# Attention phase: rescheduled layer-norm statistics, x loads, low-half flips and softmax-sum inversion across slots

A Trainium2 kernel in raw Bass, reviewed for correctness before it was run.

## The reference

~~~python
import numpy as np
import jax
import jax.numpy as jnp
def _softmax(x, axis=-1):
    return jax.nn.softmax(x, axis=axis)
def _gelu(x):
    return jax.nn.gelu(x, approximate=True)
def _silu(x):
    return jax.nn.silu(x)
def _sigmoid(x):
    return jax.nn.sigmoid(x)
def _layernorm(x, axis=-1, eps=1e-05):
    m = jnp.mean(x, axis=axis, keepdims=True)
    v = jnp.var(x, axis=axis, keepdims=True)
    return (x - m) / jnp.sqrt(v + eps)
def _scatter_add(tgt, idx, src, axis=0):
    return tgt.at[idx].add(src)
def _segment_sum(src, seg, n):
    return jax.ops.segment_sum(src, seg, n)
kernel_name = 'mk_xattn_seq_d1_seqx_r4_59430a'
def setup_inputs(seed: int=0):
    np.random.seed(seed)
    _w = jnp.asarray
    def _rec_inputs():
        import jax
        import jax.numpy as jnp
        _rk = jax.random.key(seed)
        x = -0.0002928 + 1 * jax.random.normal(jax.random.fold_in(_rk, 1), (32, 128, 512), jnp.float32)
        _lenS = 128 - jax.random.randint(jax.random.fold_in(_rk, 7), (32,), 0, max(1, 128 // 4) + 1, jnp.int32)
        _lenS2 = 128 - jax.random.randint(jax.random.fold_in(_rk, 8), (32,), 0, max(1, 128 // 4) + 1, jnp.int32)
        _ctx_2048P = jax.random.normal(jax.random.fold_in(_rk, 11), (32, 16, 512), jnp.float32)
        _ctx_2048c = jax.random.dirichlet(jax.random.fold_in(_rk, 511), 0.3 * jnp.ones((16,), jnp.float32), (32, 128))
        _ctx_2048t = jnp.einsum('bsk,bkd->bsd', _ctx_2048c, _ctx_2048P)
        _ctx_2048t = _ctx_2048t * jax.lax.rsqrt(jnp.mean(jnp.square(_ctx_2048t)) + 1e-12) * 0.953939
        ctx_2048 = -1.39393e-06 + 0.999914 * (_ctx_2048t + 0.3 * jax.random.normal(jax.random.fold_in(_rk, 611), (32, 128, 512), jnp.float32))
        _validS = jnp.arange(128)[None, :] < _lenS[:, None]
        _validS2 = jnp.arange(128)[None, :] < _lenS2[:, None]
        _causal = jnp.tril(jnp.ones((128, 128), dtype=bool))
        mask_1x1xSxS2_fc1 = jnp.where(jnp.broadcast_to(_validS2[0:1, None, None, :], (1, 1, 128, 128)), 1.0, 0.0).astype(jnp.float32)
        mask_Bx1xSxS2_ff1 = jnp.where(jnp.ones((32, 1, 128, 128), dtype=bool), 1.0, 0.0).astype(jnp.float32)
        return (x, ctx_2048, mask_1x1xSxS2_fc1, mask_Bx1xSxS2_ff1)
    x, ctx_2048, mask_1x1xSxS2_fc1, mask_Bx1xSxS2_ff1 = _rec_inputs()
    def _L0_xattn_setup():
        import jax, jax.numpy as jnp
        import numpy as np
        H = 512
        NH = 16
        HD = H // NH
        EPS = 1e-05
        def gelu(x):
            return 0.5 * x * (1.0 + jnp.tanh(0.7978845608028654 * x * (1.0 + 0.044715 * x * x)))
        def layernorm(x, scale, bias):
            m = jnp.mean(x, axis=-1, keepdims=True)
            v = jnp.mean(jnp.square(x - m), axis=-1, keepdims=True)
            return (x - m) * jax.lax.rsqrt(v + EPS) * scale + bias
        def split_heads(x):
            b, s, _ = x.shape
            return x.reshape(b, s, NH, HD).transpose(0, 2, 1, 3)
        def merge_heads(x):
            b, nh, s, hd = x.shape
            return x.transpose(0, 2, 1, 3).reshape(b, s, nh * hd)
        def attention(q, k, v, mask):
            scores = jnp.einsum('bhqd,bhkd->bhqk', q, k) / jnp.sqrt(jnp.float32(HD))
            scores = scores * mask - 10000.0 * (1.0 - mask)
            probs = jax.nn.softmax(scores, axis=-1)
            return jnp.einsum('bhqk,bhkd->bhqd', probs, v)
        key = jax.random.key(seed)
        ks = jax.random.split(key, 16)
        b, s, t = (2, 256, 256)
        w = lambda k, i, o: jax.random.normal(k, (i, o), jnp.float32) * 0.02
        inp = {'hidden_states': jax.random.normal(ks[0], (b, s, H), jnp.float32), 'encoder_states': jax.random.normal(ks[1], (b, t, H), jnp.float32), 'ltor_mask': jnp.tril(jnp.ones((1, 1, s, s), jnp.float32)), 'cross_mask': jnp.ones((b, 1, s, t), jnp.float32), 'ln1_s': jnp.ones((H,), jnp.float32), 'ln1_b': jnp.zeros((H,), jnp.float32), 'w_qkv': w(ks[2], H, 3 * H), 'b_qkv': jnp.zeros((3 * H,), jnp.float32), 'w_ao': w(ks[3], H, H), 'b_ao': jnp.zeros((H,), jnp.float32), 'ln2_s': jnp.ones((H,), jnp.float32), 'ln2_b': jnp.zeros((H,), jnp.float32), 'w_q': w(ks[4], H, H), 'b_q': jnp.zeros((H,), jnp.float32), 'w_kv': w(ks[5], H, 2 * H), 'b_kv': jnp.zeros((2 * H,), jnp.float32), 'w_co': w(ks[6], H, H), 'b_co': jnp.zeros((H,), jnp.float32), 'ln3_s': jnp.ones((H,), jnp.float32), 'ln3_b': jnp.zeros((H,), jnp.float32), 'w1': w(ks[7], H, 4 * H), 'b1': jnp.zeros((4 * H,), jnp.float32), 'w2': w(ks[8], 4 * H, H), 'b2': jnp.zeros((H,), jnp.float32)}
        return inp
    _L0_xattn_all = _L0_xattn_setup()
    _L0_xattn_in = {k: v for k, v in _L0_xattn_all.items() if k in ('ln1_s', 'ln1_b', 'w_qkv', 'b_qkv', 'w_ao', 'b_ao', 'ln2_s', 'ln2_b', 'w_q', 'b_q', 'w_kv', 'b_kv', 'w_co', 'b_co', 'ln3_s', 'ln3_b', 'w1', 'b1', 'w2', 'b2')}
    del _L0_xattn_all
    return {'x': x, 'ctx_2048': ctx_2048, 'mask_1x1xSxS2_fc1': mask_1x1xSxS2_fc1, 'mask_Bx1xSxS2_ff1': mask_Bx1xSxS2_ff1, 'L0_xattn_ln1_s': _L0_xattn_in['ln1_s'], 'L0_xattn_ln1_b': _L0_xattn_in['ln1_b'], 'L0_xattn_w_qkv': _L0_xattn_in['w_qkv'], 'L0_xattn_b_qkv': _L0_xattn_in['b_qkv'], 'L0_xattn_w_ao': _L0_xattn_in['w_ao'], 'L0_xattn_b_ao': _L0_xattn_in['b_ao'], 'L0_xattn_ln2_s': _L0_xattn_in['ln2_s'], 'L0_xattn_ln2_b': _L0_xattn_in['ln2_b'], 'L0_xattn_w_q': _L0_xattn_in['w_q'], 'L0_xattn_b_q': _L0_xattn_in['b_q'], 'L0_xattn_w_kv': _L0_xattn_in['w_kv'], 'L0_xattn_b_kv': _L0_xattn_in['b_kv'], 'L0_xattn_w_co': _L0_xattn_in['w_co'], 'L0_xattn_b_co': _L0_xattn_in['b_co'], 'L0_xattn_ln3_s': _L0_xattn_in['ln3_s'], 'L0_xattn_ln3_b': _L0_xattn_in['ln3_b'], 'L0_xattn_w1': _L0_xattn_in['w1'], 'L0_xattn_b1': _L0_xattn_in['b1'], 'L0_xattn_w2': _L0_xattn_in['w2'], 'L0_xattn_b2': _L0_xattn_in['b2']}
def reference(x, ctx_2048, mask_1x1xSxS2_fc1, mask_Bx1xSxS2_ff1, L0_xattn_ln1_s, L0_xattn_ln1_b, L0_xattn_w_qkv, L0_xattn_b_qkv, L0_xattn_w_ao, L0_xattn_b_ao, L0_xattn_ln2_s, L0_xattn_ln2_b, L0_xattn_w_q, L0_xattn_b_q, L0_xattn_w_kv, L0_xattn_b_kv, L0_xattn_w_co, L0_xattn_b_co, L0_xattn_ln3_s, L0_xattn_ln3_b, L0_xattn_w1, L0_xattn_b1, L0_xattn_w2, L0_xattn_b2):
    import jax
    import jax.numpy as jnp
    def _L0_xattn_ref(hidden_states, encoder_states, ltor_mask, cross_mask, ln1_s, ln1_b, w_qkv, b_qkv, w_ao, b_ao, ln2_s, ln2_b, w_q, b_q, w_kv, b_kv, w_co, b_co, ln3_s, ln3_b, w1, b1, w2, b2):
        import jax, jax.numpy as jnp
        import numpy as np
        H = 512
        NH = 16
        HD = H // NH
        EPS = 1e-05
        def gelu(x):
            return 0.5 * x * (1.0 + jnp.tanh(0.7978845608028654 * x * (1.0 + 0.044715 * x * x)))
        def layernorm(x, scale, bias):
            m = jnp.mean(x, axis=-1, keepdims=True)
            v = jnp.mean(jnp.square(x - m), axis=-1, keepdims=True)
            return (x - m) * jax.lax.rsqrt(v + EPS) * scale + bias
        def split_heads(x):
            b, s, _ = x.shape
            return x.reshape(b, s, NH, HD).transpose(0, 2, 1, 3)
        def merge_heads(x):
            b, nh, s, hd = x.shape
            return x.transpose(0, 2, 1, 3).reshape(b, s, nh * hd)
        def attention(q, k, v, mask):
            scores = jnp.einsum('bhqd,bhkd->bhqk', q, k) / jnp.sqrt(jnp.float32(HD))
            scores = scores * mask - 10000.0 * (1.0 - mask)
            probs = jax.nn.softmax(scores, axis=-1)
            return jnp.einsum('bhqk,bhkd->bhqd', probs, v)
        ln_out = layernorm(hidden_states, ln1_s, ln1_b)
        qkv = ln_out @ w_qkv + b_qkv
        q, k, v = jnp.split(qkv, 3, axis=-1)
        ctx = merge_heads(attention(split_heads(q), split_heads(k), split_heads(v), ltor_mask))
        attn_out = ctx @ w_ao + b_ao
        x = hidden_states + attn_out
        ln_out = layernorm(x, ln2_s, ln2_b)
        q = ln_out @ w_q + b_q
        kv = encoder_states @ w_kv + b_kv
        k, v = jnp.split(kv, 2, axis=-1)
        ctx = merge_heads(attention(split_heads(q), split_heads(k), split_heads(v), cross_mask))
        cross_out = ctx @ w_co + b_co
        x = x + cross_out
        ln_out = layernorm(x, ln3_s, ln3_b)
        mlp_out = gelu(ln_out @ w1 + b1) @ w2 + b2
        return x + mlp_out
    x = _L0_xattn_ref(x, ctx_2048, mask_1x1xSxS2_fc1, mask_Bx1xSxS2_ff1, L0_xattn_ln1_s, L0_xattn_ln1_b, L0_xattn_w_qkv, L0_xattn_b_qkv, L0_xattn_w_ao, L0_xattn_b_ao, L0_xattn_ln2_s, L0_xattn_ln2_b, L0_xattn_w_q, L0_xattn_b_q, L0_xattn_w_kv, L0_xattn_b_kv, L0_xattn_w_co, L0_xattn_b_co, L0_xattn_ln3_s, L0_xattn_ln3_b, L0_xattn_w1, L0_xattn_b1, L0_xattn_w2, L0_xattn_b2)
    return x
_drawn_inputs = setup_inputs
def setup_inputs(seed=0):
    import zlib
    import numpy as np
    out = dict(_drawn_inputs(seed))
    spreads = {'L0_xattn_ln1_s': (1.0, 0.6),
     'L0_xattn_ln1_b': (0.0, 0.403),
     'L0_xattn_b_qkv': (0.0, 0.1),
     'L0_xattn_b_ao': (0.0, 0.1),
     'L0_xattn_ln2_s': (1.0, 0.6),
     'L0_xattn_ln2_b': (0.0, 0.8),
     'L0_xattn_b_q': (0.0, 2.0),
     'L0_xattn_b_kv': (0.0, 0.1),
     'L0_xattn_b_co': (0.0, 0.1),
     'L0_xattn_ln3_s': (1.0, 0.2),
     'L0_xattn_ln3_b': (0.0, 0.325),
     'L0_xattn_b1': (0.0, 0.1),
     'L0_xattn_b2': (0.0, 0.1)}
    factors = {'L0_xattn_w_q': 7.061}
    for name, (base, spread) in spreads.items():
        noise = np.random.default_rng([zlib.crc32(name.encode()), seed]).standard_normal(out[name].shape)
        drawn = base * np.exp(spread * noise) if base else spread * noise
        out[name] = jnp.asarray(drawn.astype(out[name].dtype))
    for name, factor in factors.items():
        out[name] = (out[name] * factor).astype(out[name].dtype)
    return out
~~~

## The kernel before

This version passed the check below.

Parts that the change does not touch are left out, as marked.

~~~python
import math
from contextlib import ExitStack
import concourse.bass as bass
from concourse import mybir
from concourse.alu_op_type import AluOpType as ALU
ACT = mybir.ActivationFunctionType
F32 = mybir.dt.float32
F32R = mybir.dt.float32r
F16 = mybir.dt.float16
BF16 = mybir.dt.bfloat16
AX_X = mybir.AxisListType.X
P = 128
NH = 16
HD = 32
HQ = P // HD
EPS = 1e-5
MASKED = 10000.0
I32 = mybir.dt.int32
TOP = 2.0 ** 14
EXPONENT = 0x7F800000
TINY = 2.0 ** -100
LEAST = 3.0e38
HI, LO = 0, 1
PASSES = ((LO, HI), (HI, LO), (HI, HI))
# ... lines 25 to 40 left out
def xattn_layer(nc, a, out):
    B, S, H = a["x"].shape
    KC = H // P
    F = a["w1"].shape[1]
    FC = F // P
    GB = 2
    NG = B // GB
    NS = KC * GB
    MB = 4
    NM = B // MB
    SCALE = 1.0 / math.sqrt(HD)
    assert S == P and NH * HD == H and KC == 4 and NG == 16 and NM >= 2
    with ExitStack() as top:
        def sem(name):
            return top.enter_context(nc.semaphore(name))
        def sb(name, shape, dt=F32, where=top):
            each = 64 // mybir.dt.size(dt)
            room = -(-math.prod(shape[1:]) // each) * each
            place = where.enter_context(nc.sbuf_tensor(name, [shape[0], room], dt))
# ... lines 60 to 64 left out
        def ps(name, shape, dt=F32, where=top):
            return where.enter_context(nc.psum_tensor(name, shape, dt))
        x1_dram = nc.dram_tensor("x_after_self", (B, S, H), F32, kind="Internal").ap()
        x2_dram = nc.dram_tensor("x_after_cross", (B, S, H), F32, kind="Internal").ap()
# ... lines 69 to 74 left out
        CONSTANTS = 8
        SELF, CROSS, UP, DOWN = range(4)
        WK, WQ, WV, WO = range(4)
# ... lines 78 to 83 left out
        U = len(units[0])
        assert all(len(u) == U for u in units)
        w16 = [sb("w16_0", [P, U, 2, KC, H], F16)]
        with nc.sbuf_tensor("raw_wt", [P, U, KC, H], F32) as place:
            raw_wt = place
        w16 += [sb(f"w16_{i}", [P, U, 2, KC, H], F16) for i in (1, 2)]
        HOME = (0, 1, 2, 0)
# ... lines 91 to 93 left out
        with nc.sbuf_tensor("qk", [P, 2, KC, GB * P], F32) as place:
            q_t, k_t = place[:, 0], place[:, 1]
        mlp_xT = sb("mlp_xT", [P, 2, KC, MB * P], F16)
        W_AT = (0, 5, 11, 12)
# ... lines 98 to 103 left out
        BK, BQ, BO, BR = range(4)
# ... lines 105 to 116 left out
        most_dram = nc.dram_tensor("most_of_partitions", (P, 6), F32, kind="Internal").ap()
        scale_step, scales_ready, norm_scaled = sem("scale_step"), sem("scales_ready"), sem("norm_scaled")
        KQ_SELF, VO_SELF, W_CROSS, X_CROSS, W_MLP, X_MLP = range(1, 7)
# ... lines 120 to 135 left out
        PIECES = [(u, c) for u in range(U) for c in range(KC)]
        MLP_PIECES = [(st, u, c) for u in range(U) for st in (UP, DOWN) for c in range(KC)]
        AHEAD = 3 * KC
        w_stage = sb("w_stage", [P, 2, H])
        LOOK_CROSS, LOOK_ENC, SPLIT_CROSS, LOOK_MLP, SPLIT_MLP = 0, 16, 48, 64, 96
# ... lines 141 to 159 left out
        res_in = [sem(f"res_in{b}") for b in range(GB)]
        stored = [sem(f"stored{b}") for b in range(GB)]
        names = ("sc_done pt_done pv_done k_done q_done v_done o_done xT_done encT_done cT_done exp_done pT_copied "
                 "k_copied q_copied v_copied xTh_done encTh_done cTh_done scaled mask_begun masked  inverted normal "
                 "xTl_done encTl_done cTl_done stats_done aggr_done "
                 "rstd_done spread_out stats_seen xn_done centred eps_added y_done mask_ready res_ready")
        s = {name: sem(name) for name in names.split()}
        def attention(st):
# ... lines 168 to 185 left out
            pT = buf("pT", [P, KC, HQ, P])
            cT = buf("cT", [P, GB, 2, KC, P], F16)
            stat = buf("stat", [P, GB, 6])
            mv = buf("mv", [P, GB, 2])
            rstd = buf("rstd", [P, GB, 1])
            cv = buf("cv", [P, 2, KC, P], F16)
            bv = buf("bv", [P, KC])
            bv16 = buf("bv16", [P, 2, KC], F16)
            all_most = buf("all_most", [P, P * 6])
            ps_s = ps("a_ps_s", [P, HQ, KC, P], F32, st)
            ps_t = ps("a_ps_t", [P, HQ, P], F32, st)
            ps_c = ps("a_ps_c", [P, KC, P], F32, st)
            ps_q = ps("a_ps_q", [P, KC, P], F32, st)
            ps_v = [x[:].rearrange("p c t -> p (c t)") for x in (ps_c, ps_q)]
            ps_r = ps_v[1]
            ps_o = ps("a_ps_o", [P, KC, P], F32, st)
            gN = 2 * NG
            CTX = (2.0 ** -20, 2.0 ** -24)
            ROOT = math.sqrt(H) * 1.001
            def crosses(g):
                return (g.offset if isinstance(g, Looped) else g) >= NG
            def leads(g):
                return isinstance(g, int) and g >= gN
            def norms_ahead(g):
                return not isinstance(g, int) or g + 2 <= gN + 1
            def flips(g, n, nxt, last):
                if not nxt:
                    at_end = {(gN - 1, 4): (gN, 0), (gN - 1, 5): (gN, 1), (gN, 0): (gN + 1, 0), (gN, 1): (gN + 1, 1)}
                    return [("x", *at_end[g, n])] if last and (g, n) in at_end else []
                if not crosses(g + 1):
                    return [("x", g + 1, n - 2)] if not last and n in (2, 3) else []
                if opens(g + 1):
                    return [("x", g + 1, n - 2), ("enc", g + 1, n - 2)] if last and n in (2, 3) else []
                if last:
                    return [("enc", g + 1, 0)] if n == 2 else []
                return {0: [("x", g + 1, 0)], 2: [("x", g + 1, 1)], 3: [("enc", g + 1, 1)]}.get(n, [])
            def opens(g):
                return isinstance(g, int) and g in (0, NG)
            def x_cols(g, h, b):
                if leads(g):
                    k = (g - gN) * GB + b
                    return mlp_xT[:, h, :, k * P:(k + 1) * P]
                return xT[:, h, :, b * P:(b + 1) * P]
            def weights(g, h):
                return w16[crosses(g)][:, :, h]
            def lag(g, n, by):
                return (g, n - by) if n >= by else (g - 1, n - by + NS)
            def slot_no(g, n):
                return g * NS + n + 1
            def run(engine, slot):
                for n in range(2, NS):
                    slot(-1, n, False, False, True)
                for n in range(NS):
                    slot(0, n, True, False, True)
                for n in range(NS):
                    slot(1, n, True, True, True)
                with engine.Fori(0, NG - 8) as i:
                    g = Looped(i, 1, 2)
                    for n in range(NS):
                        slot(g, n, True, True, True)
                for g in range(NG - 6, NG + 2):
                    for n in range(NS):
                        slot(g, n, True, True, True)
                with engine.Fori(0, NG - 8) as i:
                    g = Looped(i, 1, NG + 2)
                    for n in range(NS):
                        slot(g, n, True, True, True)
                for g in range(gN - 6, gN - 1):
                    for n in range(NS):
                        slot(g, n, True, True, True)
                for n in range(NS):
                    slot(gN - 1, n, True, True, False)
                for n in range(NS):
                    slot(gN, n, False, True, False)
            def split_here(g, n):
                return [(u, c) for u in slot_splits.get((g, n), ()) for c in range(KC)] if isinstance(g, int) else []
            def visit(g, n):
                if isinstance(g, Looped):
                    if n % 2 == 0:
                        first = NG + 2 if crosses(g) else 2
                        k = (g - first) * KC + n // 2
                        return ("look mlp", k + LOOK_MLP, k) if crosses(g) else ("look enc", k + LOOK_ENC, k)
                    return None
                if 0 <= g * NS + n + 1 < 16:
                    return "look cross", LOOK_CROSS + g * NS + n + 1, g * NS + n + 1
                for kind, first, number, start in (("split cross", SPLIT_CROSS, 16, NG - 5),
                                                   ("split mlp", SPLIT_MLP, AHEAD, gN - 5)):
                    k = (g - start) * KC + n // 2
                    if n % 2 == 0 and 0 <= k < number:
                        return kind, first + k, k
                return None
            def visited(g, n):
                if n > 0:
                    return visit(g, n - 1)
                return visit(g - 1, NS - 1) if isinstance(g, int) else None
            def parity(k):
                return (k.offset if isinstance(k, Looped) else k) % 2
# ... lines 283 to 288 left out
            SPREAD = (range(0, 2), range(2, 5))
            SPREAD_AT = {(-1, 3): 0, (-1, 5): 1}
            def known(g, least):
                return not isinstance(g, int) or g >= least
            with nc.Block() as block:
                @block.sync
                def _(sp):
                    def row(g, b):
                        r = (g - gN if leads(g) else g - NG if crosses(g) else g) * GB + b
                        return r if isinstance(r, int) else bass.ds(at(r), 1)
                    def load_x(g, b):
                        if known(g, 1):
                            sp.wait_ge(s["centred"], at(g * GB - GB + b + 1))
# ... lines 302 to 317 left out
                    def store(g, b):
                        sp.wait_ge(s["y_done"], at(g * GB + b + 1))
                        dst = x2_dram if crosses(g) else x1_dram
                        sp.dma_start(dst[row(g, b)], y_t[:, b]).then_inc(stored[b], 16)
                    def pass_piece(g, n):
                        if visit(g, n) is None:
                            return
                        kind, no, k = visit(g, n)
                        if isinstance(no, Looped) or no >= 2:
                            sp.wait_ge(stage_used, at(no - 1))
                        if kind == "look enc":
                            src = a["ctx"][bass.ds(at(k), 1)]
                        elif kind == "look mlp":
                            flat = (a["w1"].rearrange("(p r) f -> p (r f)", p=P) if n < KC else
                                    a["w2"].rearrange("(p r) f -> p (r f)", p=P))
# ... lines 333 to 338 left out
                    def slot(g, n, cur, prev, nxt):
                        if n == 0 and isinstance(g, int) and g in (NG - 2, gN - 2):
                            sp.wait_ge(s["xn_done"], (g + 2) * GB)
                            load_norm(sp, CROSS if g == NG - 2 else UP)
                        if isinstance(g, int) and g in (NG - 6, gN - 6):
                            again = g == gN - 6
                            if n == 2:
                                sp.wait_ge(most_done, 3 + 3 * again)
                                if again:
                                    sp.wait_ge(most_shared, 16)
                                sp.dma_start(most_dram, most[:]).then_inc(most_out, 16)
                            if n == 3:
                                sp.wait_ge(most_out, 16 + 16 * again)
                                if again:
                                    sp.wait_ge(scales_ready, W_CROSS)
                                sp.dma_start(all_most[:], most_dram.rearrange("(a q) k -> a (q k)", a=1
                                                                              ).to_broadcast([P, P * 6])
                                             ).then_inc(most_shared, 16)
                        if n == 0 and isinstance(g, int) and g == NG + 1:
                            for b in range(GB):
                                sp.wait_ge(stored[b], 16 * NG)
                        if (g, n) == (-1, 2):
                            load_x(1, 0)
                            load_x(1, 1)
                        if n == 0 and cur and nxt and crosses(g + 1):
                            load_enc(g + 1, 0)
                            load_enc(g + 1, 1)
                        if n == 3 and cur and nxt:
                            load_mask(g + 1, 0)
                            load_mask(g + 1, 1)
                        if n in (2, 5) and prev:
                            store(g - 1, n // 5)
                        if n in (4, 6) and cur:
                            load_res(g, n // 6)
                        if n == 7 and norms_ahead(g + 1):
                            if isinstance(g, int) and g in (NG - 3, gN - 3):
                                for b in range(GB):
                                    sp.wait_ge(stored[b], 16 * (NG - 4 if g == NG - 3 else NG + 3))
                            load_x(g + 3, 0)
                            load_x(g + 3, 1)
                        if (g, n) == (0, 0):
                            load_params(sp, CROSS)
                        if (g, n) == (NG + 1, 0):
                            load_params(sp, UP)
                        pass_piece(g, n)
                    for b in range(GB):
                        load_x(0, b)
                    load_norm(sp, SELF)
                    for c in range(KC):
                        load_raw(sp, WK, c)
                    load_params(sp, SELF)
                    for u in (WQ, WV):
                        for c in range(KC):
                            load_raw(sp, u, c)
                    for b in range(GB):
                        load_mask(0, b)
                    for c in range(KC):
                        load_raw(sp, WO, c)
                    run(sp, slot)
                @block.tensor
                def _(pe):
                    def scores(g, b):
                        pe.wait_ge(s["k_copied"], at((g + 1) * KC))
                        pe.wait_ge(s["q_copied"], at((g + 1) * KC))
                        if b > 0 or known(g, 1):
                            pe.wait_ge(s["masked"], at((g * GB + b) * KC))
                        cols = slice(b * P, (b + 1) * P)
# ... lines 406 to 411 left out
                    def transpose_probs(g, n):
                        pe.wait_ge(s["normal"], at(slot_no(g, n)))
                        if n >= 1 or known(g, 1):
                            pe.wait_ge(s["pT_copied"], at(slot_no(*lag(g, n, 1))))
                        for j in range(HQ):
                            last = nc.tensor.transpose(ps_t[:, j], p_s[:, n % 2, j], ident[:])
                        last.then_inc(s["pt_done"], 1)
                    def weigh_values(g, n):
                        b, c = divmod(n, KC)
                        pe.wait_ge(s["pT_copied"], at(slot_no(g, n)))
                        if c == 0:
                            pe.wait_ge(s["v_copied"], at(g * GB + b + 1))
# ... lines 424 to 448 left out
                    def keys(g, c):
                        if c == 0:
# ... lines 451 to 453 left out
                            if opens(g) and crosses(g):
                                pe.wait_ge(stage_used, LOOK_MLP)
                            elif opens(g):
                                pe.wait_ge(w_lo_done, KC)
                        if c > 0:
                            pe.wait_ge(s["k_copied"], at(g * KC + c))
                        columns(g, WK, encT if crosses(g) else xT, c, "k_done")
                    def queries(g, c):
                        if c == 0 and opens(g) and not crosses(g):
                            pe.wait_ge(w_lo_done, 2 * KC)
                        if c > 0:
                            pe.wait_ge(s["q_copied"], at(g * KC + c))
                        elif known(g, 2):
                            pe.wait_ge(s["y_done"], at((g - 1) * GB))
                        elif known(g, 1):
# ... lines 469 to 588 left out
                def _(act):
                    def copy_probs(g, n):
                        act.wait_ge(s["pt_done"], at(slot_no(g, n)))
                        if n >= KC or known(g, 1):
                            act.wait_ge(s["pv_done"], at(slot_no(*lag(g, n, KC))))
                        nc.scalar.copy(pT[:, n % KC], ps_t[:]).then_inc(s["pT_copied"], 1)
                    def exponent(g, n):
                        act.wait_ge(s["masked"], at(slot_no(g, n)))
                        if n >= 2 or known(g, 1):
                            act.wait_ge(s["pt_done"], at(slot_no(*lag(g, n, 2))))
                            act.wait_ge(s["inverted"], at(slot_no(*lag(g, n, 2))))
                        for j in range(HQ):
                            last = nc.scalar.activation(p_s[:, n % 2, j], t_s[:, n % 2, j], ACT.Exp, scale=-1.0,
# ... lines 602 to 615 left out
                    def copy_values(g, b):
                        act.wait_ge(s["v_done"], at(g * GB + b + 1))
                        if known(g, 1):
                            act.wait_ge(s["pv_done"], at(slot_no(g - 1, KC * b + KC - 1)))
                        nc.scalar.copy(v_t[:, b], ps_v[b]).then_inc(s["v_copied"], 1)
                    def high_flip(dst_t, done, count, free, high, by=None):
# ... lines 622 to 641 left out
                    def high_context(g, b):
                        act.wait_ge(s["pv_done"], at(slot_no(g, KC * b + KC - 1)))
                        if known(g, 1):
                            act.wait_ge(s["o_done"], at((g - 1) * GB + b + 1))
# ... lines 646 to 691 left out
                def _(dve):
                    def scale_scores(g, n):
# ... lines 694 to 697 left out
                        nc.vector.tensor_tensor(ps_s[:, :, c], ps_s[:, :, c],
                                                m_mul[:, b].unsqueeze(1).to_broadcast([P, HQ, P]),
                                                ALU.mult).then_inc(s["scaled"], 1)
                    def mask_scores(g, n):
                        b, c = divmod(n, KC)
                        if not known(g, 1) and (n < 2 or c == 0):
                            dve.wait_ge(s["scaled"], at(slot_no(g, n)))
                        for j in range(HQ):
                            last = nc.vector.tensor_tensor_reduce(
                                out=t_s[:, n % 2, j], in0=ps_s[:, j, c], in1=m_add[:, b], scale=-1.0,
                                scalar=LEAST, op0=ALU.add, op1=ALU.min, accum_out=mx[:, n % 2, j:j + 1])
                        last.then_inc(s["masked"], 1)
                    def invert_sums(g, n):
                        dve.wait_ge(s["exp_done"], at(slot_no(g, n)))
                        if n >= 2 or known(g, 1):
                            dve.wait_ge(s["normal"], at(slot_no(*lag(g, n, 2))))
                        nc.vector.reciprocal(rcp[:, n % 2], sums[:, n % 2]).then_inc(s["inverted"], 1)
                    def output_row(g, b):
                        k = g * GB + b + 1
                        dve.wait_ge(s["res_ready"], at(k))
                        if known(g, 1):
                            dve.wait_ge(stored[b], at(16 * g))
                        dve.wait_ge(s["o_done"], at(k))
                        nc.vector.scalar_tensor_tensor(out=y_t[:, b], in0=ps_r, scalar=back[:, crosses(g), BO:BO + 1],
# ... lines 722 to 736 left out
                    def low_context(g, b):
                        low_flip(cT[:, b, HI], cT[:, b, LO], "cTh_done", g * GB + b + 1, "cTl_done", ps_o, CTX[crosses(g)])
                    def statistics(g, b):
                        dve.wait_ge(x_in[b], at(16 * (g + 1)))
                        nc.vector.bn_stats(stat[:, b], x_t[:, b]).then_inc(s["stats_done"], 1)
                    def moments(g, b):
                        nc.vector.bn_aggr(mv[:, b], stat[:, b]).then_inc(s["aggr_done"], 1)
                    def centre(g, b):
                        k = g * GB + b + 1
                        dve.wait_ge(s["aggr_done"], at(k))
                        if known(g, 1):
                            dve.wait_ge(s["xT_done"], at(k - GB))
                        if b == 0 and (opens(g) or leads(g)):
                            dve.wait_ge(norm_scaled, 3 if leads(g) else 1 + crosses(g))
                        nc.vector.scalar_tensor_tensor(
                            out=xn[:, b], in0=x_t[:, b], scalar=mv[:, b, 0:1], in1=norm_row[:, 0],
                            op0=ALU.subtract, op1=ALU.mult).then_inc(s["centred"], 1)
                    def norm(g, b):
                        k = g * GB + b + 1
                        dve.wait_ge(s["centred"], at(k))
                        dve.wait_ge(s["rstd_done"], at(k))
                        nc.vector.scalar_tensor_tensor(
                            out=xn[:, b], in0=xn[:, b], scalar=rstd[:, b], in1=norm_row[:, 1],
                            op0=ALU.mult, op1=ALU.add).then_inc(s["xn_done"], 1)
                    def slot(g, n, cur, prev, nxt):
                        ahead = norms_ahead(g)
                        if n == 2 and opens(g):
                            add_row(int(crosses(g)))
                        if n % KC == 0 and (cur if n >= 2 else prev):
                            invert_sums(*lag(g, n, 2))
                        if cur:
                            scale_scores(g, n)
                        if n in (1, 4) and prev:
                            output_row(g - 1, n // 4)
                        if n % KC == 0 and cur and known(g, 1):
                            dve.wait_ge(s["scaled"], at(slot_no(g, n)))
                            dve.sem_inc(s["mask_begun"], 1)
                        if n % KC and (cur if n >= 2 else prev):
                            if cur:
                                dve.wait_ge(s["scaled"], at(slot_no(g, n)))
                            invert_sums(*lag(g, n, 2))
                        if cur:
                            mask_scores(g, n)
                        if n == 2 and prev:
                            low_context(g - 1, 1)
                        if n == 6 and cur:
                            low_context(g, 0)
                        for what, k, b in flips(g, n, nxt, False):
                            (flip_x if what == "x" else flip_enc)(k, b)
                        if cur or prev or n < 4:
                            split_weights(g, n)
                        for what, k, b in flips(g, n, nxt, True):
                            (flip_x if what == "x" else flip_enc)(k, b)
                        if not (cur or prev) and n >= 4:
                            split_weights(g, n)
                        if ahead and g != -1:
                            norm_part(g + 2, n)
                        elif ahead and n == 7:
                            for k in range(NS):
                                norm_part(1, k)
                    def norm_part(g, n):
                        if n == 0:
                            statistics(g, 0)
                            statistics(g, 1)
                        if n == 1:
                            dve.wait_ge(s["stats_done"], at(g * GB + 2))
                            dve.sem_inc(s["stats_seen"], 1)
                            moments(g, 0)
                            moments(g, 1)
                        if n in (4, 6):
                            centre(g, (n - 4) // 2)
                        if n in (5, 7) and not known(g, 2):
                            norm(g, (n - 5) // 2)
                    count = [0]
                    def step(i):
                        count[0] += 1
                        i.then_inc(scale_step, 1)
                        dve.wait_ge(scale_step, count[0])
                    def powers(first, last):
                        cols = slice(first, last)
                        step(nc.vector.tensor_scalar(big[:, cols], big[:, cols], TINY, 1.0 / TOP, ALU.max, ALU.mult))
                        step(nc.vector.tensor_scalar(power[:, cols].bitcast(I32), big[:, cols].bitcast(I32), EXPONENT,
                                                     None, ALU.bitwise_and))
                        step(nc.vector.reciprocal(up_by[:, cols], power[:, cols]))
                    def scale_norm(st):
                        dve.wait_ge(norm_in, 32 * (st + 1))
                        k = SX + st
                        step(nc.vector.tensor_reduce(part[:], norm_row[:], AX_X, ALU.max, apply_absolute_value=True))
                        step(nc.vector.tensor_tensor(big[:, k:k + 1], part[:, 0:1], part[:, 1:2], ALU.add))
                        step(nc.vector.tensor_scalar(big[:, k:k + 1], big[:, k:k + 1], ROOT, None, ALU.mult))
# ... lines 827 to 867 left out
                    def look(g, n):
                        kind, no, k = visited(g, n)
                        dve.wait_ge(stage_in[parity(no)], at(arrivals(no)))
                        if kind == "look cross":
                            nc.vector.tensor_reduce(peaks[:, 0, k:k + 1], w_stage[:, parity(no)], AX_X, ALU.max,
                                                    apply_absolute_value=True).then_inc(stage_used, 1)
                        elif kind.startswith("look"):
                            j = n // 2
                            nc.vector.tensor_reduce(fresh[:, j:j + 1], w_stage[:, parity(no)], AX_X, ALU.max,
# ... lines 877 to 954 left out
                    def split_weights(g, n):
# ... lines 956 to 966 left out
                        if (g, n) == (-1, 4):
                            look_self((WV, WO), 2)
                        if visited(g, n) is not None:
                            look(g, n)
                        if (g, n) in ((NG - 6, 1), (gN - 6, 1)):
                            largest(CROSS if g < NG else UP)
                        if (g, n) in ((NG - 6, 5), (gN - 6, 5)):
                            scales(CROSS if g < NG else UP)
                        if (g, n) in ((NG - 2, 3), (gN - 2, 3)):
                            input_scales(CROSS if g < NG else UP)
                    for b in range(GB):
                        statistics(0, b)
                    for b in range(GB):
                        dve.wait_ge(s["stats_done"], b + 1)
# ... lines 981 to 990 left out
                def _(pool):
                    def root(g, b):
                        pool.wait_ge(s["aggr_done"], at(g * GB + b + 1))
                        nc.gpsimd.tensor_tensor(rstd[:, b], mv[:, b, 1:2], eps_t[:], ALU.add
# ... lines 995 to 1006 left out
                    def prepare_mask(g, b):
                        k = 2 * (g * GB + b)
                        pool.wait_ge(mask_in[b], at(16 * (g + 1)))
                        if known(g, 1):
                            pool.wait_ge(s["masked"], at(slot_no(g - 1, KC * b + KC - 1)))
                        nc.gpsimd.tensor_tensor(m_mul[:, b], m_raw[:, b], scale_t[:].to_broadcast([P, P]),
                                                ALU.mult).then_inc(s["mask_ready"], 1)
                        nc.gpsimd.tensor_scalar(m_add[:, b], m_raw[:, b], MASKED, -MASKED, ALU.mult,
                                                ALU.add).then_inc(s["mask_ready"], 1)
                    def normalise(g, n):
                        pool.wait_ge(s["inverted"], at(slot_no(g, n)))
                        nc.gpsimd.tensor_tensor(p_s[:, n % 2], p_s[:, n % 2],
                                                rcp[:, n % 2].unsqueeze(2).to_broadcast([P, HQ, P]),
                                                ALU.mult).then_inc(s["normal"], 1)
                    def residual(g, b):
                        pool.wait_ge(res_in[b], at(16 * (g + 1)))
                        if b == 0 and opens(g):
                            pool.wait_ge(row_ready, 1 + crosses(g))
                        nc.gpsimd.tensor_tensor(res_t[:, b], res_t[:, b], bias_row[:, crosses(g)],
                                                ALU.add).then_inc(s["res_ready"], 1)
                    def slot(g, n, cur, prev, nxt):
                        if cur if n >= 2 else prev:
                            normalise(*lag(g, n, 2))
                        if n == 0 and cur:
                            prepare_mask(g, 1)
                        if n == 7 and nxt:
                            prepare_mask(g + 1, 0)
                        if n == (2 if g != -1 else 7) and norms_ahead(g):
                            root(g + 2, 0)
                            root(g + 2, 1)
                        if n in (5, 7) and norms_ahead(g) and known(g, 0) and g != -1:
                            norm(g + 2, (n - 5) // 2)
                        if n == 6 and cur:
                            residual(g, 0)
                        if n == 0 and prev:
                            residual(g - 1, 1)
                    nc.gpsimd.memset(eps_t[:], EPS).then_inc(s_const, 1)
                    nc.gpsimd.memset(neg_half[:], -0.5).then_inc(s_const, 1)
                    nc.gpsimd.memset(ident[:], 0.0).then_inc(s_const, 1)
                    nc.gpsimd.memset(ones_row[:], 1.0).then_inc(s_const, 1)
                    nc.gpsimd.memset(latest[:], 0.0).then_inc(s_const, 1)
                    nc.gpsimd.memset(most[:], 0.0).then_inc(s_const, 1)
                    nc.gpsimd.memset(scale_t[:], SCALE).then_inc(s_const, 1)
                    pool.wait_ge(s_const, CONSTANTS - 1)
                    nc.gpsimd.affine_select(out=ident[:], in_=ident[:], compare_op=ALU.not_equal, fill=1.0,
                                            base=0, pattern=[[-1, P]], channel_multiplier=1).then_inc(s_const, 1)
                    root(0, 0)
                    root(0, 1)
                    run(pool, slot)
        m_x_in = [sem(f"m_x_in{b}") for b in range(MB)]
        m_res_in = [sem(f"m_res_in{b}") for b in range(MB)]
        m_stored = [sem(f"m_stored{b}") for b in range(MB)]
        m_names = ("h_done gelu_done gh_done gl_done down_done m_xT_done m_xTh_done m_xTl_done m_stats_done "
                   "m_aggr_done m_centred m_eps_added m_rstd_done m_xn_done m_y_done m_res_ready")
        m = {name: sem(name) for name in m_names.split()}
        def mlp(st, x_src, dst):
            LAG = 2
            w1 = (w16[HOME[UP]][:, :, HI], w16[HOME[UP]][:, :, LO])
            w2 = (w16[HOME[DOWN]][:, :, HI], w16[HOME[DOWN]][:, :, LO])
            TF = MB * P
# ... lines 1067 to 1078 left out
            def known(g, least):
                return not isinstance(g, int) or g >= least
            def run(engine, steps):
                steps(0, False, True)
# ... lines 1083 to 1092 left out
            with nc.Block() as block:
                @block.sync
                def _(sp):
                    def load_x(g, b):
                        if b >= 2 or known(g, 2):
                            sp.wait_ge(m["m_xn_done"], at((g - 1) * MB + b - 1))
# ... lines 1099 to 1106 left out
                    def steps(g, prev, nxt):
# ... lines 1108 to 1112 left out
                        if prev and nxt:
                            for b in range(MB):
                                load_x(g + 1, b)
                        elif nxt:
                            for b in (0, 1):
                                load_x(1, b)
                            for j in range(6):
                                pass_pieces(j)
# ... lines 1121 to 1124 left out
                        if not prev:
                            for b in range(GB):
                                sp.wait_ge(stored[b], 16 * 2 * NG)
                    def pass_pieces(j):
                        for k in split_here(j):
# ... lines 1130 to 1134 left out
                    for b in range(GB):
                        sp.wait_ge(stored[b], 16 * (NG + 2 * MB // GB))
                    run(sp, steps)
                    for b in range(MB):
# ... lines 1139 to 1232 left out
                def _(dve):
# ... lines 1234 to 1240 left out
                    def flip(g, b):
                        dve.wait_ge(m["m_xTh_done"], at((g - 1) * MB + b + 1))
                        cols = slice(b * P, (b + 1) * P)
                        nc.vector.tensor_tensor(xT[:, LO, :, cols], ps_x[b % 2][:], xT[:, HI, :, cols],
                                                ALU.subtract).then_inc(m["m_xTl_done"], 1)
                    def statistics(g, b):
                        dve.wait_ge(m_x_in[b], at(16 * g))
                        nc.vector.bn_stats(stat[:, b], x_t[:, b % 2]).then_inc(m["m_stats_done"], 1)
# ... lines 1249 to 1292 left out
                def _(pool):
                    def root(g, b):
                        pool.wait_ge(m["m_aggr_done"], at((g - 1) * MB + b + 1))
                        nc.gpsimd.tensor_tensor(rstd[:, b], mv[:, b, 1:2], eps_t[:], ALU.add
# ... lines 1297 to 1315 left out
_NAMES = {
# ... lines 1317 to 1321 left out
def kernel(**inputs):
# ... lines 1323 to 1327 left out
    for short, name in _NAMES.items():
        v = _np.ascontiguousarray(inputs[name])
        arrays[f"in_{short}"] = v
        args[short] = nc.dram_tensor(f"in_{short}", v.shape, mybir.dt.from_np(v.dtype), kind="ExternalInput").ap()
    shape = arrays["in_x"].shape
    out = nc.dram_tensor("out", shape, F32, kind="ExternalOutput").ap()
# ... lines 1334 to 1337 left out
~~~

## The change

The change spreads the look-ahead layer-norm work more evenly over the slots. The x tile of batch 0 is fetched two slots sooner, so its statistics can run at the end of one group, with batch 1's at the start of the next. The whole norm of group 1 moves out of the lead-in slots into slot (0, 0), with the pool engine's roots moved to match. Some flips are pulled ahead of the weight splitting, and the inversion at slot 1 now precedes the output row.

~~~diff
--- before.py
+++ after.py
@@ -209,14 +209,14 @@
             def norms_ahead(g):
                 return not isinstance(g, int) or g + 2 <= gN + 1
             def flips(g, n, nxt, last):
                 if not nxt:
-                    at_end = {(gN - 1, 4): (gN, 0), (gN - 1, 5): (gN, 1), (gN, 0): (gN + 1, 0), (gN, 1): (gN + 1, 1)}
-                    return [("x", *at_end[g, n])] if last and (g, n) in at_end else []
+                    inside = {(gN - 1, 4): (gN, 0), (gN - 1, 5): (gN, 1), (gN, 0): (gN + 1, 0), (gN, 1): (gN + 1, 1)}
+                    return [("x", *inside[g, n])] if not last and (g, n) in inside else []
                 if not crosses(g + 1):
                     return [("x", g + 1, n - 2)] if not last and n in (2, 3) else []
                 if opens(g + 1):
-                    return [("x", g + 1, n - 2), ("enc", g + 1, n - 2)] if last and n in (2, 3) else []
+                    return [("enc" if last else "x", g + 1, n - 2)] if n in (2, 3) else []
                 if last:
                     return [("enc", g + 1, 0)] if n == 2 else []
                 return {0: [("x", g + 1, 0)], 2: [("x", g + 1, 1)], 3: [("enc", g + 1, 1)]}.get(n, [])
             def opens(g):
@@ -369,14 +369,17 @@
                         if n in (2, 5) and prev:
                             store(g - 1, n // 5)
                         if n in (4, 6) and cur:
                             load_res(g, n // 6)
-                        if n == 7 and norms_ahead(g + 1):
+                        if (g, n) == (-1, 7):
+                            load_x(2, 0)
+                            load_x(2, 1)
+                        elif n in (5, 7) and norms_ahead(g + 1):
+                            b = n // 7
                             if isinstance(g, int) and g in (NG - 3, gN - 3):
-                                for b in range(GB):
-                                    sp.wait_ge(stored[b], 16 * (NG - 4 if g == NG - 3 else NG + 3))
-                            load_x(g + 3, 0)
-                            load_x(g + 3, 1)
+                                sp.wait_ge(stored[0], 16 * (NG - 4 if g == NG - 3 else NG + 3))
+                                sp.wait_ge(stored[1], 16 * (NG - 4 if g == NG - 3 else NG + 3))
+                            load_x(g + 3, b)
                         if (g, n) == (0, 0):
                             load_params(sp, CROSS)
                         if (g, n) == (NG + 1, 0):
                             load_params(sp, UP)
@@ -765,14 +768,18 @@
                         if n % KC == 0 and (cur if n >= 2 else prev):
                             invert_sums(*lag(g, n, 2))
                         if cur:
                             scale_scores(g, n)
+                        if n == 1 and prev:
+                            if cur:
+                                dve.wait_ge(s["scaled"], at(slot_no(g, n)))
+                            invert_sums(*lag(g, n, 2))
                         if n in (1, 4) and prev:
                             output_row(g - 1, n // 4)
                         if n % KC == 0 and cur and known(g, 1):
                             dve.wait_ge(s["scaled"], at(slot_no(g, n)))
                             dve.sem_inc(s["mask_begun"], 1)
-                        if n % KC and (cur if n >= 2 else prev):
+                        if n % KC and (cur if n >= 2 else prev and n != 1):
                             if cur:
                                 dve.wait_ge(s["scaled"], at(slot_no(g, n)))
                             invert_sums(*lag(g, n, 2))
                         if cur:
@@ -788,16 +795,23 @@
                         for what, k, b in flips(g, n, nxt, True):
                             (flip_x if what == "x" else flip_enc)(k, b)
                         if not (cur or prev) and n >= 4:
                             split_weights(g, n)
-                        if ahead and g != -1:
+                        if (g, n) == (0, 0):
+                            statistics(1, 0)
+                            for k in (0, 1, 4, 5, 6, 7):
+                                norm_part(1, k)
+                        elif (g, n) == (0, 2):
+                            statistics(2, 0)
+                            norm_part(2, 0)
+                        elif (g, n) == (0, 3):
+                            norm_part(2, 1)
+                        elif ahead and g != -1 and (g, n) != (0, 1):
                             norm_part(g + 2, n)
-                        elif ahead and n == 7:
-                            for k in range(NS):
-                                norm_part(1, k)
+                        if n == 7 and g != -1 and norms_ahead(g + 1):
+                            statistics(g + 3, 0)
                     def norm_part(g, n):
                         if n == 0:
-                            statistics(g, 0)
                             statistics(g, 1)
                         if n == 1:
                             dve.wait_ge(s["stats_done"], at(g * GB + 2))
                             dve.sem_inc(s["stats_seen"], 1)
@@ -1030,9 +1044,12 @@
                         if n == 0 and cur:
                             prepare_mask(g, 1)
                         if n == 7 and nxt:
                             prepare_mask(g + 1, 0)
-                        if n == (2 if g != -1 else 7) and norms_ahead(g):
+                        if (g, n) == (0, 0):
+                            root(1, 0)
+                            root(1, 1)
+                        if n == (2 if g != 0 else 4) and g != -1 and norms_ahead(g):
                             root(g + 2, 0)
                             root(g + 2, 1)
                         if n in (5, 7) and norms_ahead(g) and known(g, 0) and g != -1:
                             norm(g + 2, (n - 5) // 2)
~~~

## The check

The check is the build for the chip, then a run in the instruction-level simulator with its race detector on. The run must end, and the outputs must be finite and agree with the reference within bounds. The ways it can end:

A. it passes
B. a data race: two accesses to the same memory (SBUF, PSUM or DRAM) that nothing orders, a PSUM bank conflict among them
C. a semaphore race: a wait that different increments can meet, or an increment or clear that is not ordered with a wait and can change what the wait sees
D. deadlock or hang: instructions wait on each other for ever, whether the build finds the cycle, the simulator stops, or the run times out
E. NaN or inf turns up in an output or on the way
F. wrong values: finite, but they differ from the reference by more than the check allows
G. a read of memory that was never written or still holds another tile's data, or an access out of bounds
H. the build refuses the kernel: no space, an operand or instruction that the hardware rules do not allow, or a check of the builder such as low-precision accumulation
I. the chip stops the program with an error

## The review, before the run

**Least trusted: the lead-in, slots (-1, 5) to (0, 0), between sync and vector.**

`load_x(g, b)` waits `s["centred"] >= g*GB - GB + b + 1`. For `load_x(2, 0)` that is 3, and for `load_x(2, 1)` it is 4. The prologue handles group 0 and brings `centred` to 2. Counts 3 and 4 can come only from `centre(1, 0)` and `centre(1, 1)`.

Before the change, vector ran those at the end of slot (-1, 7). Now they run under `if (g, n) == (0, 0)`, at the end of that slot.

Sync first reaches the wait at (-1, 5). The new branch `elif n in (5, 7) and norms_ahead(g + 1)` does not exclude g = -1. `norms_ahead(0)` is true and `b = 5 // 7 = 0`, so it calls `load_x(2, 0)`. Slot (-1, 7) then calls `load_x(2, 0)` again, plus `load_x(2, 1)`. Even without the stray call, sync would block at (-1, 7).

Sync still owes `pass_piece(-1, 7)`, the last line of that slot. `visit(-1, 7)` computes -8 + 7 + 1 = 0, so it is "look cross" piece 0. No other visible code issues that piece.

Vector in slot (0, 0) runs `scale_scores`, `mask_scores`, then `split_weights(0, 0)`, because `cur` is true. There `visited(0, 0)` returns `visit(-1, 7)`, so `look` waits `stage_in[0] >= arrivals(0)`. This precedes the `statistics(1, 0)` / `norm_part(1, k)` block in program order.

The cycle is therefore:
- Vector waits for stage piece 0 before it may centre group 1.
- Sync waits for group 1's centring before it may send piece 0.

Pool's `root(1, 0)` waits on `aggr_done >= 3` behind the same point, and the other engines run out of work. In the old order vector raised `centred` to 4 before slot (0, 0), so the cycle was open.

If the hidden lines of `split_weights` or `arrivals` broke the cycle, the duplicate `load_x(2, 0)` would still be a fault. Two DMAs would write `x_t[:, 0]` with nothing between them. `x_in[0]` would run 16 ahead, so `statistics(g, 0)` would pass early. That would be a race.

**Steady state, checked and sound:**
- `load_x(g+3, 0)` at n = 5 needs `centre(g+2, 0)` from vector's n = 4. `load_x(g+3, 1)` at n = 7 needs n = 6. Vector's `look`s ahead of each centring need only pieces sent before the load, so there is no cycle.
- `statistics(g+3, 0)` at n = 7 overwrites `stat[:, 0]` after `centre(g+2, ·)` waited on `aggr_done`.
- `stats_done` still counts two per group. `norm_part(·, 0)` supplies batch 1, so `g*GB + 2` is right. Groups 1, 2 and 33 each get both halves.
- `moments(2, 0)` at (0, 3) overwrites `mv` after `norm(1, ·)` waited on `rstd_done`, so pool has read it.
- Later `moments` writes remain behind `invert_sums`, whose `normal` wait covers pool's earlier root.
- Pool's roots are group 0 before `run`, group 1 at (0, 0), group 2 at (0, 4) and the rest at n = 2. Each group is done once, in rising order.
- Inversion at n = 1 runs once: the later branch has `prev and n != 1`. It keeps the `scaled` wait, and `normal` protects `rcp`.
- For g = 13 and 29 the `stored` waits precede both loads. The required counts were issued in earlier slots.
- For flips, the same set runs in the same b order, only earlier in the slot. The matching tensor and scalar code is partly hidden.
- No shape, dtype, PSUM allocation or arithmetic changes, so numerics and build rules are low risk.

Chances: A 4%, B 5%, C 1%, D 87%, E 0.5%, F 1%, G 1%, H 0.3%, I 0.2%.

Forecast: D

## The result

The version deadlocked.

~~~text
DeadlockException: Deadlock detected!
simulate(): machine quiescent with 28 timeline(s) still parked — deadlock:
  core 0 I-11639: parked on SemWait { wait: SyncWait { sync_type: semaphore, id: 166, ant_name: Some("aggr_done"), wait_mode: sem_ge_imm, wait_value: Some(3), wait_reg: None }, receive_overhead_ns: 35 }
  core 0 I-11641: parked on DeviceAcquire { device: Engine { engine: Pool, component: WAIT_STAGE }, role: OTHER, parts: DeviceParts { mask: 65535, mode: 0 } }
  core 0 I-11643: parked on DeviceAcquire { device: Engine { engine: Pool, component: WAIT_STAGE }, role: OTHER, parts: DeviceParts { mask: 65535, mode: 0 } }
  core 0 I-11645: parked on DeviceAcquire { device: Engine { engine: Pool, component: WAIT_STAGE }, role: OTHER, parts: DeviceParts { mask: 65535, mode: 0 } }
  core 0 I-11647: parked on DeviceAcquire { device: Engine { engine: Pool, component: WAIT_STAGE }, role: OTHER, parts: DeviceParts { mask: 65535, mode: 0 } }
  core 0 I-11649: parked on DeviceAcquire { device: Engine { engine: Pool, component: WAIT_STAGE }, role: OTHER, parts: DeviceParts { mask: 65535, mode: 0 } }
  core 0 I-11651: parked on DeviceAcquire { device: Engine { engine: Pool, component: WAIT_STAGE }, role: OTHER, parts: DeviceParts { mask: 65535, mode: 0 } }
  core 0 I-11653: parked on DeviceAcquire { device: Engine { engine: Pool, component: WAIT_STAGE }, role: OTHER, parts: DeviceParts { mask: 65535, mode: 0 } }
  core 0 I-11655: parked on DeviceAcquire { device: Engine { engine: Pool, component: WAIT_STAGE }, role: OTHER, parts: DeviceParts { mask: 65535, mode: 0 } }
  core 0 I-6517: parked on DeviceAcquire { device: Engine { engine: Activation, component: WAIT_STAGE }, role: OTHER, parts: DeviceParts { mask: 65535, mode: 0 } }
  core 0 I-6517: parked on SemWait { wait: SyncWait { sync_type: semaphore, id: 159, ant_name: Some("masked"), wait_mode: sem_ge_imm, wait_value: Some(2), wait_reg: None }, receive_overhead_ns: 8 }
  core 0 I-6518: parked on DeviceAcquire { device: Engine { engine: Activation, component: WAIT_STAGE }, role: OTHER, parts: DeviceParts { mask: 65535, mode: 0 } }
  core 0 I-6519: parked on DeviceAcquire { device: Engine { engine: Activation, component: WAIT_STAGE }, role: OTHER, parts: DeviceParts { mask: 65535, mode: 0 } }
  core 0 I-6520: parked on DeviceAcquire { device: Engine { engine: Activation, compon
~~~

## The repair

A later version passed the same check. Against the failing version:

~~~diff
--- before.py
+++ after.py
@@ -364,32 +364,32 @@
                             load_enc(g + 1, 0)
                             load_enc(g + 1, 1)
                         if n == 3 and cur and nxt:
                             load_mask(g + 1, 0)
                             load_mask(g + 1, 1)
                         if n in (2, 5) and prev:
                             store(g - 1, n // 5)
                         if n in (4, 6) and cur:
                             load_res(g, n // 6)
-                        if (g, n) == (-1, 7):
-                            load_x(2, 0)
-                            load_x(2, 1)
-                        elif n in (5, 7) and norms_ahead(g + 1):
+                        if n in (5, 7) and g != -1 and norms_ahead(g + 1):
                             b = n // 7
                             if isinstance(g, int) and g in (NG - 3, gN - 3):
                                 sp.wait_ge(stored[0], 16 * (NG - 4 if g == NG - 3 else NG + 3))
                                 sp.wait_ge(stored[1], 16 * (NG - 4 if g == NG - 3 else NG + 3))
                             load_x(g + 3, b)
                         if (g, n) == (0, 0):
                             load_params(sp, CROSS)
                         if (g, n) == (NG + 1, 0):
                             load_params(sp, UP)
                         pass_piece(g, n)
+                        if (g, n) == (0, 0):
+                            load_x(2, 0)
+                            load_x(2, 1)
                     for b in range(GB):
                         load_x(0, b)
                     load_norm(sp, SELF)
                     for c in range(KC):
                         load_raw(sp, WK, c)
                     load_params(sp, SELF)
                     for u in (WQ, WV):
                         for c in range(KC):
                             load_raw(sp, u, c)
~~~

## Which parts matter

Each of these was run through the same check:

- only the part of the repair at lines 373 to 376 (from `if (g, n) == (-1, 7):`) of the failing version: deadlocked, as before
- only the part of the repair at lines 387 to 387 (from `for b in range(GB):`) of the failing version: deadlocked, as before

## Why

The fault is a crossed order between the sync and vector programs in the lead-in. Vector's `centre` for group 1 moved later, while sync's loads for group 2, which wait for it, stayed early and one was added.

**Sync, in code order.** `run` starts with slots (-1, 2) to (-1, 7).
- At (-1, 2), sync issues `load_x(1, 0)` and `load_x(1, 1)`.
- At (-1, 5), `elif n in (5, 7) and norms_ahead(g + 1)` holds: `norms_ahead(0)` is true and `b = n // 7` is 0. Sync enters `load_x(2, 0)`.
- Its wait is `at(g * GB - GB + b + 1)`, which is 4 - 2 + 0 + 1 = 3 on `centred`.
- At (-1, 7), after the loads, comes `pass_piece(-1, 7)`. `visit(-1, 7)` gives -8 + 7 + 1 = 0, so this call sends "look cross" piece 0.

**Vector, in code order.**
- Group 0's two centrings account for `centred` up to 2. The prologue lines that would do this are partly left out.
- In slot (0, 0) vector runs `mask_scores`, then `split_weights`. That calls `look`, because `visited(0, 0)` is `visit(-1, 7)`. `look` waits for piece 0 in `stage_in`.
- Only after that does the new branch `if (g, n) == (0, 0):` run group 1's statistics, moments and centring, which would make counts 3 and 4.

So sync, at (-1, 5), waits for a centring that lies behind vector's `look`. Vector waits at that `look` for a piece that lies behind sync's wait.

**The message fits.** Pool is parked on `aggr_done` with `wait_value: Some(3)`. That is `root(1, 0)` in pool's slot (0, 0): 1*2 + 0 + 1 = 3. Count 3 comes from `moments(1, 0)`, behind the same `look`. The scalar engine waits for `masked` at 2, which is slot (0, 1). Both are consequences. The text is cut off before any line naming sync or vector, so the two ends of the cycle come from the code.

**The repair has two parts, and neither passes alone.**

Lines 373 to 376 drop the (-1, 7) branch and add `g != -1`. All three early load calls go, so sync reaches `pass_piece(-1, 7)`. Alone, this part leaves group 2 with no load at all. `statistics(2, 0)` at (0, 2) waits for `x_in[0]` at 48, and only groups 0 and 1 have been loaded, giving 32. Sync's next x load, `load_x(3, 0)` at (0, 5), lies behind piece 5's wait in slot (0, 4) for `stage_used` at 4, which vector's `look` raises only in slot (0, 3); that load also has its own wait for `centred` at 5, which is `centre(2, 0)`. That is a second deadlock by the code; the run says only that it deadlocked.

Line 387 adds the two `load_x(2, ·)` calls after `pass_piece(0, 0)`. Alone, it leaves the waits at (-1, 5) and (-1, 7) in front of piece 0, and that run deadlocked too.

Together they cure the fault. Pieces 0 and 1 leave before sync waits for 3 and 4, so vector can finish slot (0, 0) and raise them. The repair also removes the duplicate `load_x(2, 0)`.

The rest of the change stayed as it was in the repaired version, which passed: the flips, the inversion at slot 1, the roots and the split statistics.

**Not settled.** No run separates the stray (-1, 5) load from the (-1, 7) pair. By the counts either alone would deadlock, since (-1, 7) also waits before its own `pass_piece`; not run. Whether the new loads had to come after `pass_piece(0, 0)` rather than before it is also not run. By the code, piece 0 would already be out in either place.

## On a chip

By the code it would hang on a chip as well: the two engine programs wait on each other's later instructions, and no timing opens that cycle. The Trainium skill's page "Debugging Trainium Hangs" gives an unsatisfiable set of semaphore waits as a cause of kernel hangs; an execute that outlives its timeout ends with `NRT_TIMEOUT` or status 1204. The kernel was not run on a chip here.

## The review in hindsight

The review was right in letter and cause. The deciding step was to turn the argument of `load_x(2, 0)` into the number 3, find that only `centre(1, 0)` can supply it, and then place both that call and `pass_piece(-1, 7)` in their own engine's order. Evaluating `norms_ahead(0)` and `5 // 7` for g = -1 also exposed the stray earlier load.

It predicted that pool's `root(1, 0)` would stand at `aggr_done >= 3`, and the tool printed exactly that wait. It treated this as an effect of the cycle and not as part of it, which agrees with the code.

It also marked the hidden lines of `split_weights` and `arrivals` as the place where the argument could break, and the failing run gave no sign that they did.

## What to carry to other kernels

When work on one engine moves to a later slot, list every wait on the semaphore it raises. Then check what each waiting engine still has to send after that wait, and whether the moved work now sits behind it. Evaluate new conditions such as `n in (5, 7)` for the lead-in trips with real numbers, because a branch written for the steady state can also fire there. When a load is removed from one place, check that each group's load is still issued exactly once: here half of the repair alone deadlocked too.
